# TensorE waits around the wide-adjacency count and the branch that picks the aggregation path

A Trainium2 kernel in raw Bass, reviewed for correctness before it was run.

## The reference

~~~python
import numpy as np
import jax
import jax.numpy as jnp
def _softmax(x, axis=-1):
    return jax.nn.softmax(x, axis=axis)
def _gelu(x):
    return jax.nn.gelu(x, approximate=True)
def _silu(x):
    return jax.nn.silu(x)
def _sigmoid(x):
    return jax.nn.sigmoid(x)
def _layernorm(x, axis=-1, eps=1e-5):
    m = jnp.mean(x, axis=axis, keepdims=True)
    v = jnp.var(x, axis=axis, keepdims=True)
    return (x - m) / jnp.sqrt(v + eps)
def _scatter_add(tgt, idx, src, axis=0):
    return tgt.at[idx].add(src)
def _segment_sum(src, seg, n):
    return jax.ops.segment_sum(src, seg, n)
kernel_name = 'mk_adj_resnorm_d1_adj_1024_f1cb15'
def setup_inputs(seed: int = 0):
    np.random.seed(seed)
    _w = jnp.asarray
    def _rec_inputs():
        import jax
        import jax.numpy as jnp
        _gk = jax.random.key(seed)
        x = -0.0002928 + 1 * jax.random.normal(jax.random.fold_in(_gk, 1), (32, 512, 1024), jnp.float32)
        _w = (1.0 + jnp.arange(512, dtype=jnp.float32)) ** -0.5
        _w = _w / _w.mean()
        _pij = jnp.clip(0.0625 * _w[:, None] * _w[None, :], 0.0, 1.0)
        _a = jax.random.uniform(jax.random.fold_in(_gk, 2), (32, 512, 512)) < _pij
        adj = _a.astype(jnp.int32)
        return x, adj
    x, adj = _rec_inputs()
    def _L0_gnn_setup():
        import jax, jax.numpy as jnp
        import numpy as np
        NEG_INF = -9000000000000000.0
        ALPHA = 0.2
        H, F = (16, 64)
        key = jax.random.key(seed)
        k1, k2, k3, k4, k5 = jax.random.split(key, 5)
        B, N, D = (8, 512, 1024)
        h = jax.random.normal(k1, (B, N, D), dtype=jnp.float32)
        adj = jax.random.randint(k2, (B, N, N), 0, 2, dtype=jnp.int32)
        adj_weight = jax.random.uniform(k3, (B, N, N), dtype=jnp.float32)
        W = jax.random.normal(k4, (1, D, D), dtype=jnp.float32) * (1.414 * (6.0 / (2 * D)) ** 0.5)
        a = jax.random.normal(k5, (1, H, 2 * F, 1), dtype=jnp.float32) * 0.1
        return {'h': h, 'adj': adj, 'adj_weight': adj_weight, 'W': W, 'a': a}
    _L0_gnn_all = _L0_gnn_setup()
    _L0_gnn_in = {k: v for k, v in _L0_gnn_all.items() if k in ('W', 'a', )}
    del _L0_gnn_all
    return {
        "x": x,
        "adj": adj,
        "L0_gnn_W": _L0_gnn_in["W"],
        "L0_gnn_a": _L0_gnn_in["a"],
    }
def reference(x, adj, L0_gnn_W, L0_gnn_a):
    import jax
    import jax.numpy as jnp
    def _L0_gnn_ref(h, adj, adj_weight, W, a):
        import jax, jax.numpy as jnp
        import numpy as np
        NEG_INF = -9000000000000000.0
        ALPHA = 0.2
        H, F = (16, 64)
        B, N, D = h.shape
        Wh = jnp.matmul(h, W)
        Wh = Wh.reshape(B, N, H, F).transpose(0, 2, 1, 3)
        Wh1 = jnp.matmul(Wh, a[:, :, :F, :])
        Wh2 = jnp.matmul(Wh, a[:, :, F:, :])
        e = jax.nn.leaky_relu(Wh1 + Wh2, negative_slope=ALPHA)
        mask = (adj == 0)[:, None, :, :]
        att = jnp.where(mask, NEG_INF, e)
        att = jax.nn.softmax(att, axis=-1)
        att = att * adj_weight[:, None, :, :]
        h_prime = jnp.matmul(att, Wh)
        h_prime = h_prime.transpose(0, 2, 1, 3).reshape(B, N, H * F)
        return jax.nn.elu(h_prime)
    x = _layernorm(x + _L0_gnn_ref(x, adj, adj, L0_gnn_W, L0_gnn_a), axis=-1)
    return x
_drawn_inputs = setup_inputs
def setup_inputs(seed=0):
    import zlib
    import numpy as np
    out = dict(_drawn_inputs(seed))
    spreads = {}
    factors = {}
    for name, (base, spread) in spreads.items():
        noise = np.random.default_rng([zlib.crc32(name.encode()), seed]).standard_normal(out[name].shape)
        drawn = base * np.exp(spread * noise) if base else spread * noise
        out[name] = jnp.asarray(drawn.astype(out[name].dtype))
    for name, factor in factors.items():
        out[name] = (out[name] * factor).astype(out[name].dtype)
    return out
~~~

## The kernel before

This version passed the check below.

~~~python
from contextlib import ExitStack
import concourse.bass as bass
from concourse import mybir
P = 128
BANK = 512
ALU = mybir.AluOpType
ACT = mybir.ActivationFunctionType
AX = mybir.AxisListType
F32 = mybir.dt.float32
F32R = mybir.dt.float32r
I32 = mybir.dt.int32
NEG_INF = -9000000000000000.0
ALPHA = 0.2
EPS = 1e-5
WIDE = 4096.0
BIG = 3.0e38
def gat_layer(nc, x, adj, W, a, out):
    B, N, D = x.shape
    H = a.shape[1]
    F = D // H
    T = N // P
    K = D // P
    HALVES = D // BANK
    HB = BANK // F
    KB = BANK // P
    assert T == 4 and HALVES == 2 and K == 2 * KB and B % 2 == 0 and N == BANK
    x_rows = x.rearrange("b (t p) d -> (b t) p d", p=P)
    adj_rows = adj.rearrange("b (t p) n -> (b t) p n", p=P)
    out_rows = out.rearrange("b (t p) d -> (b t) p d", p=P)
    W_rows = W.rearrange("o (k p) n -> p (o k) n", p=P)
    a_row = a.rearrange("o h f u -> o (h f u)")
    with ExitStack() as ctx:
        def sb(name, shape, dt=F32):
            return ctx.enter_context(nc.sbuf_tensor(name, shape, dt))
        def psum(name, shape):
            return ctx.enter_context(nc.psum_tensor(name, shape, F32))
        def sem(name):
            return ctx.enter_context(nc.semaphore(name))
        W_high = sb("W_high", [P, K, D], F32R)
        W_low = sb("W_low", [P, K, D], F32R)
        x_tile = sb("x_tile", [P, 2, T, D])
        xT_high = sb("xT_high", [P, 2, K, P], F32R)
        xT_low = sb("xT_low", [P, 2, K, P], F32R)
        Wh_high = sb("Wh_high", [P, T, D], F32R)
        Wh_low = sb("Wh_low", [P, T, D], F32R)
        adj_tile = sb("adj_tile", [P, T, N])
        adjT = sb("adjT", [P, T, N], F32R)
        adjT_low = sb("adjT_low", [P, T, N], F32R)
        adj_sq = sb("adj_sq", [P, N], mybir.dt.bfloat16)
        adj_sq_sum = sb("adj_sq_sum", [P, T])
        wide_row = sb("wide_row", [P, T])
        wide_rows = sb("wide_rows", [P, 1])
        wide_count = sb("wide_count", [1, 1], I32)
        ones = sb("ones", [P, 1])
        z = sb("z", [P, T, D])
        elu_neg = sb("elu_neg", [P, 2, D])
        Wh_a = sb("Wh_a", [P, D])
        a_sum = sb("a_sum", [P, D])
        ident = sb("ident", [P, P])
        nonzero = sb("nonzero", [P, N], mybir.dt.bfloat16)
        cnt = sb("cnt", [P, 2, T])
        bound = sb("bound", [P, 2, T])
        head_sum = sb("head_sum", [P, T, H])
        e_act = sb("e_act", [P, T, H])
        row_max = sb("row_max", [P, T, H])
        expo = sb("expo", [P, T, 2, H])
        prob = sb("prob", [P, T, 2, H])
        mass = sb("mass", [P, T, 2, H])
        denom = sb("denom", [P, T, H])
        att_scale = sb("att_scale", [P, T, H])
        row_sum = sb("row_sum", [P, T])
        minus_mean = sb("minus_mean", [P, T])
        sq_sum = sb("sq_sum", [P, T])
        var = sb("var", [P, T])
        var_eps = sb("var_eps", [P, T])
        rstd = sb("rstd", [P, T])
        half_power = sb("half_power", [P, 1])
        nodes = sb("nodes", [P, 1])
        inverse_D = sb("inverse_D", [P, 1])
        eps = sb("eps", [P, 1])
        neg_inf = sb("neg_inf", [P, 2])
        exp_place = [elu_neg[:, t % 2, :] for t in range(T)]
        exp_place_last = [elu_neg[:, 0, :], elu_neg[:, 1, :], Wh_a[:], a_sum[:]]
        xT_ps = [psum(f"xT_ps{c}", [P, KB, P]) for c in range(2)]
        adjT_ps = [psum(f"adjT_ps{c}", [P, T, P]) for c in range(2)]
        Wh_ps = [psum(f"Wh_ps{h}", [P, BANK]) for h in range(2)]
        hp_ps = [psum(f"hp_ps{h}", [P, BANK]) for h in range(2)]
        W_loaded = [sem(f"W_loaded{i}") for i in range(T)]
        a_loaded = sem("a_loaded")
        x_loaded = [[sem(f"x_loaded{q}{t}") for t in range(T)] for q in range(2)]
        adj_loaded = [sem(f"adj_loaded{t}") for t in range(T)]
        out_stored = [sem(f"out_stored{t}") for t in range(T)]
        ident_ready = sem("ident_ready")
        W_high_ready = sem("W_high_ready")
        W_low_ready = sem("W_low_ready")
        const_ready = sem("const_ready")
        a_sum_ready = sem("a_sum_ready")
        adj_float = sem("adj_float")
        xT_done = sem("xT_done")
        adjT_done = sem("adjT_done")
        Wh_done = sem("Wh_done")
        hp_done = sem("hp_done")
        xT_high_ready = sem("xT_high_ready")
        xT_low_ready = sem("xT_low_ready")
        adjT_ready = sem("adjT_ready")
        adjT_low_ready = sem("adjT_low_ready")
        adj_sq_ready = sem("adj_sq_ready")
        wide_ready = sem("wide_ready")
        wide_summed = sem("wide_summed")
        wide_count_ready = sem("wide_count_ready")
        Wh_high_ready = sem("Wh_high_ready")
        Wh_low_ready = sem("Wh_low_ready")
        Wh_a_ready = sem("Wh_a_ready")
        head_sum_ready = sem("head_sum_ready")
        cnt_ready = sem("cnt_ready")
        bound_raw = sem("bound_raw")
        bound_ready = sem("bound_ready")
        softmax_step = sem("softmax_step")
        prob_ready = sem("prob_ready")
        z_ready = sem("z_ready")
        exp_ready = sem("exp_ready")
        neg_ready = sem("neg_ready")
        residual_ready = sem("residual_ready")
        y_ready = sem("y_ready")
        mean_ready = sem("mean_ready")
        sq_ready = sem("sq_ready")
        var_step = sem("var_step")
        rstd_ready = sem("rstd_ready")
        norm_ready = sem("norm_ready")
        GROUPS = [(0, T - 1), (T - 1, T)]
        SOFTMAX_STEPS = 9
        def over_batches(eng, batch):
            batch(0, 0, 0, True, False)
            with eng.Fori(0, B // 2 - 1) as turn:
                batch(2 * turn + 1, turn, 1, False, False)
                batch(2 * turn + 2, turn + 1, 0, False, False)
            batch(B - 1, B // 2 - 1, 1, False, True)
        block = ctx.enter_context(nc.Block())
        @block.sync
        def _(sp):
            def load_x(n, q, t):
                sp.dma_start(x_tile[:, q, t, :], x_rows[n, :, :]).then_inc(x_loaded[q][t], 16)
            def load_adj(n, t):
                sp.dma_start(adj_tile[:, t, :].bitcast(I32), adj_rows[n, :, :]).then_inc(adj_loaded[t], 16)
            def store(n, t):
                sp.wait_ge(norm_ready, n + 1)
                sp.dma_start(out_rows[n, :, :], z[:, t, :]).then_inc(out_stored[t], 16)
            load_x(0, 0, 0)
            for k in range(T):
                sp.dma_start(z[:, k, :], W_rows[:, k, :]).then_inc(W_loaded[k], 16)
            for k in range(T, K):
                sp.wait_ge(W_low_ready, k - T + 1)
                sp.dma_start(z[:, k - T, :], W_rows[:, k, :]).then_inc(W_loaded[k - T], 16)
            load_adj(0, 0)
            load_x(1, 0, 1)
            sp.dma_start(elu_neg[:].rearrange("p q d -> p (q d)"),
                         a_row.to_broadcast([P, 2 * D])).then_inc(a_loaded, 16)
            for t in range(1, T):
                load_adj(t, t)
                if t > 1:
                    load_x(t, 0, t)
            def batch(b, visit, q, first, last):
                for t in range(T):
                    n = T * b + t
                    if not last:
                        if not first:
                            sp.wait_ge(residual_ready, n - T + 1)
                        load_x(n + T, 1 - q, t)
                        sp.wait_ge(adjT_done, n + 1)
                        sp.wait_ge(cnt_ready, n + 1)
                        sp.wait_ge(adj_sq_ready, n + 1)
                        load_adj(n + T, t)
                    if not first and t > 0:
                        store(n - T - 1, t - 1)
                if not first:
                    store(T * b - 1, T - 1)
            over_batches(sp, batch)
            for t in range(T):
                store(T * (B - 1) + t, t)
            for t in range(T):
                sp.wait_ge(out_stored[t], 16 * B)
        @block.tensor
        def _(pe):
            def transpose_x(n, visit, q, t, first):
                pe.wait_ge(x_loaded[q][t], 16 * (visit + 1))
                for c in range(2):
                    if not first:
                        pe.wait_ge(xT_low_ready, 2 * n + c - 1)
                    for k in range(KB):
                        block_k = x_tile[:, q, t, (c * KB + k) * P:(c * KB + k + 1) * P]
                        done = nc.tensor.transpose(xT_ps[c][:, k, :], block_k, ident[:])
                    done.then_inc(xT_done, 1)
            def transpose_adj(n, t, wait_bank):
                pe.wait_ge(adj_float, n + 1)
                if wait_bank:
                    pe.wait_ge(adjT_low_ready, n - 1)
                for j in range(T):
                    done = nc.tensor.transpose(adjT_ps[t % 2][:, j, :], adj_tile[:, t, j * P:(j + 1) * P],
                                               ident[:])
                done.then_inc(adjT_done, 1)
            def product(t, k, h):
                high, low = xT_high[:, t % 2, k, :], xT_low[:, t % 2, k, :]
                cols = slice(h * BANK, (h + 1) * BANK)
                nc.tensor.matmul(Wh_ps[h][:], high, W_high[:, k, cols], start=(k == 0), stop=False)
                nc.tensor.matmul(Wh_ps[h][:], high, W_low[:, k, cols], start=False, stop=False)
                return nc.tensor.matmul(Wh_ps[h][:], low, W_high[:, k, cols], start=False, stop=(k == K - 1))
            def aggregate(b, first, adj_parts):
                for t in range(T):
                    for h in range(HALVES):
                        cols = slice(h * BANK, (h + 1) * BANK)
                        g = 2 * (T * b + t) + h
                        if not first or t > 0:
                            pe.wait_ge(z_ready, g - 1)
                        for j in range(T):
                            if t == 0:
                                pe.wait_ge(Wh_low_ready, 2 * (T * b + j) + h + 1)
                            for part in adj_parts:
                                weights = part[:, j, t * P:(t + 1) * P]
                                nc.tensor.matmul(hp_ps[h][:], weights, Wh_high[:, j, cols],
                                                 start=(j == 0 and part is adjT), stop=False)
                                done = nc.tensor.matmul(hp_ps[h][:], weights, Wh_low[:, j, cols], start=False,
                                                        stop=(j == T - 1 and part is adj_parts[-1]))
                        done.then_inc(hp_done, 1)
            def first_product():
                for k in range(K):
                    if k % KB == 0:
                        pe.wait_ge(xT_low_ready, k // KB + 1)
                    pe.wait_ge(W_low_ready, k + 1)
                    for h in range(HALVES):
                        done = product(0, k, h)
                        if k == K - 1:
                            done.then_inc(Wh_done, 1)
            pe.wait_ge(ident_ready, 2)
            pe.wait_ge(const_ready, 6)
            transpose_x(0, 0, 0, 0, True)
            def batch(b, visit, q, first, last):
                for t in range(T):
                    n = T * b + t
                    if first and t == 0:
                        first_product()
                    if t < T - 1:
                        transpose_x(n + 1, visit, q, t + 1, False)
                    elif not last:
                        transpose_x(n + 1, visit + q, 1 - q, 0, False)
                    transpose_adj(n, t, not first or t >= 2)
                    if first and t == 0:
                        continue
                    for h in range(HALVES):
                        pe.wait_ge(Wh_a_ready, 2 * n + h - 1)
                        for k in range(K):
                            if h == 0 and k % KB == 0:
                                pe.wait_ge(xT_low_ready, 2 * n + k // KB + 1)
                            done = product(t, k, h)
                        done.then_inc(Wh_done, 1)
                        if t == T - 1 and h == 0:
                            pe.wait_ge(wide_ready, b + 1)
                            nc.tensor.matmul(adjT_ps[0][0:1, 0, 0:1], wide_rows[:], ones[:],
                                             start=True, stop=True).then_inc(wide_summed, 1)
                pe.wait_ge(wide_count_ready, b + 1)
                wide = pe.value_load(wide_count[0:1, 0:1], min_val=0, max_val=N)
                pe.wait_ge(adjT_low_ready, T * b + T)
                with pe.If(wide > 0):
                    aggregate(b, first, (adjT, adjT_low))
                with pe.Else():
                    aggregate(b, first, (adjT,))
            over_batches(pe, batch)
        @block.scalar
        def _(act):
            def split_x(n, t, ):
                for c in range(2):
                    act.wait_ge(xT_done, 2 * n + c + 1)
                    nc.scalar.activation(xT_high[:, t % 2, c * KB:(c + 1) * KB, :], xT_ps[c][:],
                                         ACT.Copy).then_inc(xT_high_ready, 1)
            def exp_z(m, t, wait_square, place=exp_place):
                act.wait_ge(z_ready, 2 * m + 2)
                if wait_square:
                    act.wait_ge(sq_ready, m - 1)
                nc.scalar.activation(place[t], z[:, t, :], ACT.Exp).then_inc(exp_ready, 1)
            def square(m, t, place=exp_place):
                act.wait_ge(mean_ready, m + 1)
                nc.scalar.activation(place[t], z[:, t, :], ACT.Square,
                                     bias=minus_mean[:, t:t + 1],
                                     accum_out=sq_sum[:, t:t + 1]).then_inc(sq_ready, 1)
            def softmax_exp(b, g):
                lo, hi = GROUPS[g]
                act.wait_ge(softmax_step, SOFTMAX_STEPS * (2 * b + g) + 5)
                nc.scalar.activation(prob[:, lo:hi, :, :], expo[:, lo:hi, :, :], ACT.Exp).then_inc(prob_ready, 1)
            for k in range(K):
                act.wait_ge(W_loaded[k % T], 16 * (k // T + 1))
                nc.scalar.activation(W_high[:, k, :], z[:, k % T, :], ACT.Copy).then_inc(W_high_ready, 1)
                if k == 0:
                    split_x(0, 0)
            def batch(b, visit, q, first, last):
                for t in range(T):
                    n = T * b + t
                    if not first:
                        exp_z(n - T, t, t >= 2)
                    if t < T - 1 or not last:
                        split_x(n + 1, t + 1)
                    act.wait_ge(adjT_done, n + 1)
                    nc.scalar.activation(adjT[:, :, t * P:(t + 1) * P], adjT_ps[t % 2][:],
                                         ACT.Copy).then_inc(adjT_ready, 1)
                    if not first or t > 0:
                        act.wait_ge(adj_sq_ready, n)
                    nc.scalar.activation(adj_sq[:], adj_tile[:, t, :], ACT.Square,
                                         accum_out=adj_sq_sum[:, t:t + 1]).then_inc(adj_sq_ready, 1)
                    for h in range(HALVES):
                        act.wait_ge(Wh_done, 2 * n + h + 1)
                        nc.scalar.activation(Wh_high[:, t, h * BANK:(h + 1) * BANK], Wh_ps[h][:],
                                             ACT.Copy).then_inc(Wh_high_ready, 1)
                        if h == 0 and not first and t < T - 1:
                            square(n - T, t)
                        if h == 0 and t == T - 1:
                            softmax_exp(b, 0)
                if not first:
                    square(T * b - 1, T - 1)
                act.wait_ge(wide_summed, b + 1)
                nc.scalar.activation(wide_count[:], adjT_ps[0][0:1, 0, 0:1], ACT.Copy)\
                    .then_inc(wide_count_ready, 1)
                softmax_exp(b, 1)
                if not first:
                    act.wait_ge(sq_ready, T * b)
            over_batches(act, batch)
            m = T * (B - 1)
            exp_z(m, 0, False, exp_place_last)
            exp_z(m + 1, 1, False, exp_place_last)
            for t in range(T):
                if t + 2 < T:
                    exp_z(m + t + 2, t + 2, False, exp_place_last)
                square(m + t, t, exp_place_last)
        @block.vector
        def _(dve):
            def split_x(n, t):
                for c in range(2):
                    chunks = slice(c * KB, (c + 1) * KB)
                    dve.wait_ge(xT_high_ready, 2 * n + c + 1)
                    nc.vector.tensor_tensor(xT_low[:, t % 2, chunks, :], xT_ps[c][:],
                                            xT_high[:, t % 2, chunks, :].bitcast(F32),
                                            ALU.subtract).then_inc(xT_low_ready, 1)
            def clip_exp(m, t, place=exp_place):
                dve.wait_ge(exp_ready, m + 1)
                nc.vector.tensor_scalar(place[t], place[t], 1.0, -1.0,
                                        ALU.min, ALU.add).then_inc(neg_ready, 1)
            def residual_sum(m, t, place=exp_place):
                dve.wait_ge(residual_ready, m + 1)
                nc.vector.scalar_tensor_tensor(z[:, t, :], z[:, t, :], 0.0, place[t],
                                               ALU.max, ALU.add,
                                               accum_out=row_sum[:, t:t + 1]).then_inc(y_ready, 1)
                dve.wait_ge(y_ready, m + 1)
                nc.vector.tensor_scalar(minus_mean[:, t:t + 1], row_sum[:, t:t + 1], -1.0 / D, None,
                                        ALU.mult).then_inc(mean_ready, 1)
            def normalise(m, t):
                dve.wait_ge(rstd_ready, m + 1)
                nc.vector.tensor_scalar(z[:, t, :], z[:, t, :], minus_mean[:, t:t + 1], rstd[:, t:t + 1],
                                        ALU.add, ALU.mult).then_inc(norm_ready, 1)
            def split_Wh(n, t, h, start):
                cols = slice(h * BANK, (h + 1) * BANK)
                dve.wait_ge(Wh_high_ready, 2 * n + h + 1)
                nc.vector.tensor_tensor(Wh_low[:, t, cols], Wh_ps[h][:], Wh_high[:, t, cols].bitcast(F32),
                                        ALU.subtract).then_inc(Wh_low_ready, 1)
                if h == 0 and not start:
                    dve.wait_ge(head_sum_ready, n)
                nc.vector.tensor_tensor(Wh_a[:, cols], Wh_ps[h][:], a_sum[:, cols],
                                        ALU.mult).then_inc(Wh_a_ready, 1)
            def sum_heads(n, t):
                dve.wait_ge(Wh_a_ready, 2 * n + 2)
                nc.vector.tensor_reduce(head_sum[:, t, :], Wh_a[:].rearrange("p (h f) -> p h f", f=F),
                                        AX.X, ALU.add).then_inc(head_sum_ready, 1)
            def step(done, b, g, i):
                done.then_inc(softmax_step, 1)
                dve.wait_ge(softmax_step, SOFTMAX_STEPS * (2 * b + g) + i)
            def exponents(b, g, first):
                lo, hi = GROUPS[g]
                shape = [P, hi - lo, H]
                s, e, m = head_sum[:, lo:hi, :], e_act[:, lo:hi, :], row_max[:, lo:hi, :]
                dve.wait_ge(head_sum_ready, T * b + hi)
                if not first or g > 0:
                    dve.wait_ge(softmax_step, SOFTMAX_STEPS * (2 * b + g))
                dve.wait_ge(bound_ready, T * b + hi)
                step(nc.vector.scalar_tensor_tensor(e, s, ALPHA, s, ALU.mult, ALU.max), b, g, 1)
                step(nc.vector.tensor_tensor(m, e, bound[:, 0, lo:hi].unsqueeze(2).to_broadcast(shape), ALU.max),
                     b, g, 2)
                step(nc.vector.tensor_tensor(m, m, bound[:, 1, lo:hi].unsqueeze(2).to_broadcast(shape), ALU.min),
                     b, g, 3)
                nc.vector.tensor_scalar(expo[:, lo:hi, 1, :], m, -1.0, NEG_INF, ALU.mult, ALU.add)
                step(nc.vector.tensor_tensor(expo[:, lo:hi, 0, :], e, m, ALU.subtract), b, g, 4)
                nc.vector.tensor_scalar(expo[:, lo:hi, :, :], expo[:, lo:hi, :, :], 0.0, None,
                                        ALU.min).then_inc(softmax_step, 1)
            def scales(b, g, first):
                lo, hi = GROUPS[g]
                shape = [P, hi - lo, H]
                dve.wait_ge(prob_ready, 2 * b + g + 1)
                nc.vector.tensor_tensor(mass[:, lo:hi, 0, :], prob[:, lo:hi, 0, :],
                                        cnt[:, 0, lo:hi].unsqueeze(2).to_broadcast(shape), ALU.mult)
                step(nc.vector.tensor_tensor(mass[:, lo:hi, 1, :], prob[:, lo:hi, 1, :],
                                             cnt[:, 1, lo:hi].unsqueeze(2).to_broadcast(shape), ALU.mult),
                     b, g, 6)
                step(nc.vector.tensor_tensor(denom[:, lo:hi, :], mass[:, lo:hi, 0, :], mass[:, lo:hi, 1, :],
                                             ALU.add), b, g, 7)
                step(nc.vector.reciprocal(denom[:, lo:hi, :], denom[:, lo:hi, :]), b, g, 8)
                if not first:
                    dve.wait_ge(z_ready, 2 * T * b)
                step(nc.vector.tensor_tensor(att_scale[:, lo:hi, :], prob[:, lo:hi, 0, :], denom[:, lo:hi, :],
                                             ALU.mult), b, g, 9)
            def scale_rows(b, t, h, first):
                n = T * b + t
                dve.wait_ge(softmax_step, SOFTMAX_STEPS * (2 * b + (1 if t == T - 1 else 0) + 1))
                dve.wait_ge(hp_done, 2 * n + h + 1)
                if not first and h == 0:
                    dve.wait_ge(out_stored[t], 16 * b)
                nc.vector.tensor_tensor(
                    z[:, t, h * BANK:(h + 1) * BANK].rearrange("p (a f) -> p a f", f=F),
                    hp_ps[h][:].rearrange("p (a f) -> p a f", f=F),
                    att_scale[:, t, h * HB:(h + 1) * HB].unsqueeze(2).to_broadcast([P, HB, F]),
                    ALU.mult).then_inc(z_ready, 1)
            def adj_to_float(b, t):
                dve.wait_ge(adj_loaded[t], 16 * (b + 1))
                nc.vector.tensor_copy(adj_tile[:, t, :], adj_tile[:, t, :].bitcast(I32)).then_inc(adj_float, 1)
            for k in range(K):
                dve.wait_ge(W_high_ready, k + 1)
                nc.vector.tensor_tensor(W_low[:, k, :], z[:, k % T, :], W_high[:, k, :].bitcast(F32),
                                        ALU.subtract).then_inc(W_low_ready, 1)
                if k == 0:
                    split_x(0, 0)
            dve.wait_ge(a_loaded, 16)
            a_parts = elu_neg[:].rearrange("p q (h s f) -> p (q h) s f", s=2, f=F)
            nc.vector.tensor_tensor(a_sum[:].rearrange("p (h f) -> p h f", f=F), a_parts[:, :, 0, :],
                                    a_parts[:, :, 1, :], ALU.add).then_inc(a_sum_ready, 1)
            dve.wait_ge(a_sum_ready, 1)
            adj_to_float(0, 0)
            def batch(b, visit, q, first, last):
                for t in range(T):
                    n = T * b + t
                    if not first:
                        clip_exp(n - T, t)
                    if t < T - 1 or not last:
                        split_x(n + 1, t + 1)
                    if t < T - 1:
                        adj_to_float(b, t + 1)
                    elif not last:
                        adj_to_float(b + 1, 0)
                    dve.wait_ge(adj_float, n + 1)
                    if not first or t > 0:
                        dve.wait_ge(cnt_ready, n)
                    nc.vector.tensor_scalar(nonzero[:], adj_tile[:, t, :], 0.0, None, ALU.not_equal, ALU.add,
                                            accum_out=cnt[:, 0, t:t + 1]).then_inc(cnt_ready, 1)
                    dve.wait_ge(adjT_ready, n + 1)
                    nc.vector.tensor_tensor(adjT_low[:, :, t * P:(t + 1) * P], adjT_ps[t % 2][:],
                                            adjT[:, :, t * P:(t + 1) * P].bitcast(F32),
                                            ALU.subtract).then_inc(adjT_low_ready, 1)
                    if t == T - 1:
                        dve.wait_ge(adj_sq_ready, n + 1)
                        nc.vector.tensor_scalar(wide_row[:], adj_sq_sum[:], WIDE * WIDE, None, ALU.is_gt, ALU.add,
                                                accum_out=wide_rows[:]).then_inc(wide_ready, 1)
                    if not first and t > 0:
                        normalise(n - T - 1, t - 1)
                    split_Wh(n, t, 0, first and t == 0)
                    if t == T - 1:
                        exponents(b, 0, first)
                    if not first:
                        residual_sum(n - T, t)
                    if t == T - 1:
                        scales(b, 0, first)
                    split_Wh(n, t, 1, first and t == 0)
                    if t < T - 1:
                        sum_heads(n, t)
                scale_rows(b, 0, 0, first)
                scale_rows(b, 0, 1, first)
                sum_heads(T * b + T - 1, T - 1)
                scale_rows(b, 1, 0, first)
                if not first:
                    normalise(T * b - 1, T - 1)
                exponents(b, 1, first)
                if last:
                    clip_exp(T * b, 0, exp_place_last)
                scale_rows(b, 1, 1, first)
                scale_rows(b, 2, 0, first)
                scales(b, 1, first)
                if last:
                    clip_exp(T * b + 1, 1, exp_place_last)
                scale_rows(b, 2, 1, first)
                if last:
                    residual_sum(T * b, 0, exp_place_last)
                scale_rows(b, 3, 0, first)
                if last:
                    clip_exp(T * b + 2, 2, exp_place_last)
                    residual_sum(T * b + 1, 1, exp_place_last)
                scale_rows(b, 3, 1, first)
            over_batches(dve, batch)
            m = T * (B - 1)
            normalise(m, 0)
            clip_exp(m + 3, 3, exp_place_last)
            residual_sum(m + 2, 2, exp_place_last)
            normalise(m + 1, 1)
            residual_sum(m + 3, 3, exp_place_last)
            normalise(m + 2, 2)
            normalise(m + 3, 3)
        @block.gpsimd
        def _(pool):
            pool.memset(ident[:], 0.0).then_inc(ident_ready, 1)
            pool.wait_ge(ident_ready, 1)
            pool.affine_select(out=ident[:], in_=ident[:], compare_op=ALU.not_equal, fill=1.0, base=0,
                               pattern=[[-1, P]], channel_multiplier=1).then_inc(ident_ready, 1)
            for const, value in ((half_power, -0.5), (nodes, float(N)), (inverse_D, 1.0 / D), (eps, EPS),
                                 (neg_inf, NEG_INF), (ones, 1.0)):
                pool.memset(const[:], value).then_inc(const_ready, 1)
            pool.wait_ge(const_ready, 6)
            def row_bounds(n, t, start):
                pool.wait_ge(cnt_ready, n + 1)
                if not start:
                    pool.wait_ge(bound_ready, n)
                c = cnt[:, 0, t:t + 1]
                pool.tensor_tensor(cnt[:, 1, t:t + 1], nodes[:], c, ALU.subtract)
                pool.tensor_scalar(bound[:, 0, t:t + 1], c, float(N), -BIG, ALU.is_ge, ALU.mult)\
                    .then_inc(bound_raw, 1)
                pool.tensor_scalar(bound[:, 1, t:t + 1], c, 0.0, BIG, ALU.is_gt, ALU.mult).then_inc(bound_raw, 1)
                pool.wait_ge(bound_raw, 2 * n + 2)
                pool.tensor_tensor(bound[:, :, t:t + 1], bound[:, :, t:t + 1], neg_inf[:].unsqueeze(2), ALU.add)\
                    .then_inc(bound_ready, 1)
            def add_x(m, q, t, place=exp_place):
                pool.wait_ge(neg_ready, m + 1)
                pool.tensor_tensor(place[t], place[t], x_tile[:, q, t, :],
                                   ALU.add).then_inc(residual_ready, 1)
            def inverse_std(m, t):
                pool.wait_ge(sq_ready, m + 1)
                pool.tensor_tensor(var[:, t:t + 1], sq_sum[:, t:t + 1], inverse_D[:], ALU.mult)\
                    .then_inc(var_step, 1)
                pool.wait_ge(var_step, 2 * m + 1)
                pool.tensor_tensor(var_eps[:, t:t + 1], var[:, t:t + 1], eps[:], ALU.add).then_inc(var_step, 1)
                pool.wait_ge(var_step, 2 * m + 2)
                pool.tensor_tensor(rstd[:, t:t + 1], var_eps[:, t:t + 1], half_power[:],
                                   ALU.pow).then_inc(rstd_ready, 1)
            def batch(b, visit, q, first, last):
                for t in range(T):
                    n = T * b + t
                    row_bounds(n, t, first and t == 0)
                    if not first:
                        add_x(n - T, 1 - q, t)
                        inverse_std(n - T, t)
            over_batches(pool, batch)
            m = T * (B - 1)
            add_x(m, 1, 0, exp_place_last)
            for t in range(T):
                if t + 1 < T:
                    add_x(m + t + 1, 1, t + 1, exp_place_last)
                inverse_std(m + t, t)
def kernel(x, adj, L0_gnn_W, L0_gnn_a):
    import numpy as np
    import concourse.bacc as bacc
    from concourse.bass_utils import run_bass_kernel_spmd
    nc = bacc.Bacc("TRN2", target_bir_lowering=False, num_devices=1)
    arrays, args = {}, []
    for name, value in (("x", x), ("adj", adj), ("W", L0_gnn_W), ("a", L0_gnn_a)):
        arrays[f"in_{name}"] = np.ascontiguousarray(value)
        args.append(nc.dram_tensor(f"in_{name}", arrays[f"in_{name}"].shape,
                                   mybir.dt.from_np(arrays[f"in_{name}"].dtype), kind="ExternalInput").ap())
    out = nc.dram_tensor("out", arrays["in_x"].shape, F32, kind="ExternalOutput").ap()
    gat_layer(nc, *args, out)
    result = run_bass_kernel_spmd(nc, [arrays], core_ids=[0])
    return result.results[0]["out"]
~~~

## The change

The change shortens TensorE's pause between the last feature product of a batch and the aggregation branch. The wait for the wide-row count moves ahead of the final k step of the last product, so the register load and the branch can follow that product directly. The wait for the low part of the transposed adjacency moves into `aggregate`, behind the branch. The arithmetic and both aggregation paths stay as they were.

~~~diff
--- before.py
+++ after.py
@@ -204,8 +204,9 @@
                 nc.tensor.matmul(Wh_ps[h][:], high, W_high[:, k, cols], start=(k == 0), stop=False)
                 nc.tensor.matmul(Wh_ps[h][:], high, W_low[:, k, cols], start=False, stop=False)
                 return nc.tensor.matmul(Wh_ps[h][:], low, W_high[:, k, cols], start=False, stop=(k == K - 1))
             def aggregate(b, first, adj_parts):
+                pe.wait_ge(adjT_low_ready, T * b + T)
                 for t in range(T):
                     for h in range(HALVES):
                         cols = slice(h * BANK, (h + 1) * BANK)
                         g = 2 * (T * b + t) + h
@@ -249,17 +250,17 @@
                         pe.wait_ge(Wh_a_ready, 2 * n + h - 1)
                         for k in range(K):
                             if h == 0 and k % KB == 0:
                                 pe.wait_ge(xT_low_ready, 2 * n + k // KB + 1)
+                            if t == T - 1 and h == 1 and k == K - 1:
+                                pe.wait_ge(wide_count_ready, b + 1)
                             done = product(t, k, h)
                         done.then_inc(Wh_done, 1)
                         if t == T - 1 and h == 0:
                             pe.wait_ge(wide_ready, b + 1)
                             nc.tensor.matmul(adjT_ps[0][0:1, 0, 0:1], wide_rows[:], ones[:],
                                              start=True, stop=True).then_inc(wide_summed, 1)
-                pe.wait_ge(wide_count_ready, b + 1)
                 wide = pe.value_load(wide_count[0:1, 0:1], min_val=0, max_val=N)
-                pe.wait_ge(adjT_low_ready, T * b + T)
                 with pe.If(wide > 0):
                     aggregate(b, first, (adjT, adjT_low))
                 with pe.Else():
                     aggregate(b, first, (adjT,))
~~~

## The check

The check is the build for the chip, then a run in the instruction-level simulator with its race detector on. The run must end, and the outputs must be finite and agree with the reference within bounds. The ways it can end:

A. it passes
B. a data race: two accesses to the same memory (SBUF, PSUM or DRAM) that nothing orders, a PSUM bank conflict among them
C. a semaphore race: a wait that different increments can meet, or an increment or clear that is not ordered with a wait and can change what the wait sees
D. deadlock or hang: instructions wait on each other for ever, whether the build finds the cycle, the simulator stops, or the run times out
E. NaN or inf turns up in an output or on the way
F. wrong values: finite, but they differ from the reference by more than the check allows
G. a read of memory that was never written or still holds another tile's data, or an access out of bounds
H. the build refuses the kernel: no space, an operand or instruction that the hardware rules do not allow, or a check of the builder such as low-precision accumulation
I. the chip stops the program with an error

## The review, before the run

**Moved wait on `wide_count_ready` (greatest risk).** The wait now stands inside the product loop, at `t == T - 1 and h == 1 and k == K - 1`, ahead of `done = product(t, k, h)`. That product is the one whose last matmul carries `done.then_inc(Wh_done, 1)`. The only producer of `wide_count_ready` is ScalarE, so its program order matters.

ScalarE's `batch` runs the whole `for t in range(T)` loop first. Its last step at t = 3, h = 1 is `act.wait_ge(Wh_done, 2 * n + h + 1)`. Only after the loop come `act.wait_ge(wide_summed, b + 1)` and the activation into `wide_count` with `.then_inc(wide_count_ready, 1)`.

Numbers for batch 0, where t = 3 means n = 3:
- `Wh_done` gets 2 from `first_product`, 2 from t = 1, 2 from t = 2 and 1 from t = 3, h = 0. It stands at 7.
- TensorE then issues the wide-row sum, which raises `wide_summed` to 1. It passes `pe.wait_ge(Wh_a_ready, 6)` and issues k = 0..6 of h = 1, which is 21 of 24 matmuls.
- At k = 7 TensorE waits for `wide_count_ready >= 1`, which is still 0.
- ScalarE converts h = 0 of t = 3, runs `softmax_exp(b, 0)`, then waits for `Wh_done >= 2*3 + 1 + 1 = 8`.
- The eighth `Wh_done` comes only from the k = 7 matmul behind TensorE's wait. The first `wide_count_ready` comes only from the activation behind ScalarE's wait.

This is a closed cycle of two in-order instruction streams, with no other increment of either semaphore. The matmul cannot pass the wait, since TensorE's reordering only pulls weight loads ahead. In the old code the wait followed the product loop, so `Wh_done` reached 8 first.

The other engines cannot break the cycle. VectorE stops in `split_Wh(n, 3, 1)` on `Wh_high_ready >= 8`, and that increment is ScalarE's. GpSimd and the sync queue wait on work downstream of these. No input value matters, because the wait is unconditional. It happens in the first batch, before any row is stored.

**Steps before the cycle.** `wide_ready` comes from VectorE at t = 3 before `split_Wh(n, 3, 0)`, and needs only `adj_sq_ready >= 4` and earlier work. ScalarE issues that adjacency square before its h = 0 wait. `prob_ready` for group 0 is also issued before ScalarE's h = 1 wait. So every engine does reach the cycle, and nothing stalls sooner.

**Wait on `adjT_low_ready`, now in `aggregate`.** Both branches call `aggregate`, so each begins with `pe.wait_ge(adjT_low_ready, T * b + T)`. VectorE supplies four increments per batch, so the threshold is right. Reads of `adjT` are covered too, because VectorE waits for `adjT_ready` before each low split. Waits inside `If` and `Else` existed already, for example on `z_ready`.

**`value_load` of `wide_count`.** It no longer has a wait directly in front of it, but the moved wait precedes it on the same engine, so the read would be ordered. There is no new data race.

**PSUM.** The wide-row sum into `adjT_ps[0]` still follows `wide_ready`. VectorE signals that after the low splits, so the bank's earlier readers are done. The accumulation into `Wh_ps[1]` would only be paused, with no other start matmul in its bank.

**Build, shapes, numerics.** Operands, dtypes, tile sizes and start/stop flags are unchanged. The threshold `b + 1` uses the same loop expression as before.

**Least trust.** The line `pe.wait_ge(wide_count_ready, b + 1)` ahead of the k = 7 product deserves the least. A repair would put it back after the product loop. Alternatively, ScalarE could write `wide_count` before its h = 1 `Wh_done` wait at t = 3.

Chances: A 1%, B 1%, C 1%, D 95%, E 0%, F 1%, G 0%, H 1%, I 0%.

Forecast: D.

## The result

The version deadlocked.

~~~text
DeadlockException: Deadlock detected!
simulate(): machine quiescent with 16 timeline(s) still parked — deadlock:
  core 0 I-2597: parked on SemWait { wait: SyncWait { sync_type: semaphore, id: 129, ant_name: Some("Wh_done"), wait_mode: sem_ge_imm, wait_value: Some(8), wait_reg: None }, receive_overhead_ns: 8 }
  core 0 I-2599: parked on DeviceAcquire { device: Engine { engine: Activation, component: WAIT_STAGE }, role: OTHER, parts: DeviceParts { mask: 65535, mode: 0 } }
  core 0 I-2601: parked on DeviceAcquire { device: Engine { engine: Activation, component: WAIT_STAGE }, role: OTHER, parts: DeviceParts { mask: 65535, mode: 0 } }
  core 0 I-2603: parked on DeviceAcquire { device: Engine { engine: Activation, component: WAIT_STAGE }, role: OTHER, parts: DeviceParts { mask: 65535, mode: 0 } }
  core 0 I-3125: parked on SemWait { wait: SyncWait { sync_type: semaphore, id: 139, ant_name: Some("Wh_high_ready"), wait_mode: sem_ge_imm, wait_value: Some(8), wait_reg: None }, receive_overhead_ns: 7 }
  core 0 I-3126: parked on DeviceAcquire { device: Engine { engine: DVE, component: WAIT_STAGE }, role: OTHER, parts: DeviceParts { mask: 65535, mode: 0 } }
  core 0 I-3128: parked on DeviceAcquire { device: Engine { engine: DVE, component: WAIT_STAGE }, role: OTHER, parts: DeviceParts { mask: 65535, mode: 0 } }
  core 0 I-4036: parked on SemWait { wait: SyncWait { sync_type: semaphore, id: 143, ant_name: Some("cnt_ready"), wait_mode: sem_ge_reg, wait_value: None, wait_reg: Some("Pool_tmp_4033") }, receive_overhead_ns: 8 }
  core 0 I-4380: parked on SemWait { wait: SyncWait { sync_type: semaphore, id: 151, ant_name: Some("residual_ready"), wait_mode: sem_ge_reg, wait_value: None, wait_reg: Some("SP_tmp_104") }, receive_overhead_ns: 0 }
  core 0 I-627: parked on DeviceAcquire { device: Engine { engine: PE, component: WAIT_STAGE }, role: OTHER, parts: DeviceParts { mask: 65535, mode: 0 } }
  core 0 I-627: parked on SemWait { wait: SyncWait { sync_type: semaphore, id: 138, ant_name: Some("wide_count_ready"), wait_mode: sem_ge_imm, wait_value: Some(1), wait_reg: None }, receive_overhead_ns: 29 }
  core 0 I-628: parked on DeviceAcquire { device: Engine { engine: PE, component: WAIT_STAGE }, role: OTHER, parts: DeviceParts { mask: 65535, mode: 0 } }
  core 0 I-629: parked on DeviceAcquire { device: Engine { engine: PE, component: WAIT_STAGE }, role: OTHER, parts: DeviceParts { mask: 65535, mode: 0 } }
  core 0 I-631: parked on DeviceAcquire { device: Engine { engine: PE, component: WAIT_STAGE }, role: OTHER, parts: DeviceParts { mask: 65535, mode: 0 } }
[cut]
~~~

## The repair

A later version passed the same check. Against the failing version:

~~~diff
--- before.py
+++ after.py
@@ -313,11 +313,11 @@
                             square(n - T, t)
                         if h == 0 and t == T - 1:
                             softmax_exp(b, 0)
+                            act.wait_ge(wide_summed, b + 1)
+                            nc.scalar.activation(wide_count[:], adjT_ps[0][0:1, 0, 0:1], ACT.Copy)\
+                                .then_inc(wide_count_ready, 1)
                 if not first:
                     square(T * b - 1, T - 1)
-                act.wait_ge(wide_summed, b + 1)
-                nc.scalar.activation(wide_count[:], adjT_ps[0][0:1, 0, 0:1], ACT.Copy)\
-                    .then_inc(wide_count_ready, 1)
                 softmax_exp(b, 1)
                 if not first:
                     act.wait_ge(sq_ready, T * b)
~~~

## Why

**The fault.** The change put `pe.wait_ge(wide_count_ready, b + 1)` inside the product loop under `if t == T - 1 and h == 1 and k == K - 1:`. That is ahead of the product whose completion raises `Wh_done`. ScalarE raises `wide_count_ready` only after it has seen that increment.

**Code order on TensorE, batch 0, t = 3 (n = 3):**
1. The h = 0 product ends and raises `Wh_done` to 7: two each from t = 0, 1 and 2, and one here.
2. The wide-row matmul raises `wide_summed` to 1.
3. For h = 1, the products k = 0 to 6 are issued.
4. TensorE waits for `wide_count_ready >= 1`.
5. Behind that wait stand the k = 7 product and `done.then_inc(Wh_done, 1)`, the eighth increment.

**Code order on ScalarE, same batch, t = 3:**
1. It waits for `Wh_done >= 7`, converts the h = 0 half and runs `softmax_exp(b, 0)`.
2. At h = 1, `act.wait_ge(Wh_done, 2 * n + h + 1)` asks for 8.
3. Behind that wait, after the t loop, stand `act.wait_ge(wide_summed, b + 1)` and the copy that ends in `.then_inc(wide_count_ready, 1)`.

TensorE's step 4 needs ScalarE's step 3, which stands behind ScalarE's step 2. That step needs TensorE's step 5, which stands behind TensorE's step 4. No other engine raises either semaphore.

**The message.** Both ends are printed: `Wh_done` with `wait_value: Some(8)` and `wide_count_ready` with `wait_value: Some(1)`. The other three semaphore waits follow from the cycle:
- `Wh_high_ready` at 8 is VectorE in `split_Wh` for t = 3, h = 1. ScalarE's conversion behind the `Wh_done` wait would supply it.
- `cnt_ready` with register `Pool_tmp_4033` fits GpSimd in the first loop trip. By count it needs 5 there, and VectorE gives 4 in batch 0.
- `residual_ready` with register `SP_tmp_104` fits the sync queue at the head of the same trip. No row of batch 0 has reached its residual step.

The `WAIT_STAGE` entries name Activation, DVE and PE and fit instructions queued behind those waits, except that I-627, which holds the `wide_count_ready` wait, is printed under both kinds.

**The repair.** It moves ScalarE's `wide_summed` wait and the copy into `wide_count` up into `if h == 0 and t == T - 1:`, after `softmax_exp(b, 0)`. They now precede the h = 1 wait on `Wh_done`. `wide_summed` comes from TensorE's step 2, before its new wait, so the copy can run while h = 1 is being computed. TensorE then passes, issues k = 7 and raises `Wh_done` to 8.

This removes the cycle itself and does not merely quiet the checker. The buffers stay ordered: TensorE passes `wide_count_ready` before its next transposes into `adjT_ps[0]`. It also loads `wide_count` before it raises the next batch's `wide_summed`, which ScalarE awaits before overwriting the value.

**The other lines.** The repair keeps TensorE's early wait, one half of the cycle, and that version passed, so the early position deadlocks with ScalarE's old order and not with the repaired one. The `adjT_low_ready` wait moved into `aggregate` is also kept and lies beyond the cycle. The shift of the copy ahead of `square(T * b - 1, T - 1)` matters only in later batches.

**Not settled.** Part of the list is cut, and the two register thresholds are counted from the code, not printed. Putting TensorE's wait back after the product loop would also break the cycle, with the old program as support; that exact version was not run.

## On a chip

It would very likely hang there too, in the first batch and for any input: both waits are unconditional and each engine executes its own stream. This rests on the code and on the Trainium skill, "Debugging Trainium Hangs", which lists an unsatisfiable set of semaphore waits among the causes of a hang; a chip run was not run.

## The review in hindsight

The review was right about the cause and the letter. The deciding step was to follow the moved wait back to its only producer and read that engine's program order: "Its last step at t = 3, h = 1 is `act.wait_ge(Wh_done, 2 * n + h + 1)`", with the write of `wide_count` only after it. Strictly, the conversion of the h = 1 half follows that wait, which does not change the argument.

The review counted `Wh_done` to 7 and worked out ScalarE's wait as 8, the threshold that the tool printed, and it also predicted VectorE's stop on `Wh_high_ready >= 8`. It checked signals that lead up to the cycle and found no earlier stall.

Its second suggested repair, writing `wide_count` before ScalarE's h = 1 wait at t = 3, is the one that later passed. GpSimd and the sync queue were called downstream without counts. The printed waits on `cnt_ready` and `residual_ready` bear that out.

## What to carry to other kernels

When a wait moves earlier on one engine, list the increments that now stand behind it on that engine. Then go to the producer of the awaited semaphore and see whether its own stream waits for one of those increments, directly or through another engine, before it signals. If it does, either the wait goes back or the producer's signal moves up as well, as it did in the repair; in the second case any buffer it writes must be checked for its next reuse.
